# A change to a kernel

A Trainium2 kernel in raw Bass. Each change is traced through the code before it is run; then its result is given, and at the end why.

## The inputs

The reference program's inputs, by name, type and shape:

~~~text
L0_attn_x: float32 [8, 512, 128]
L0_attn_wq: float32 [128, 128]
L0_attn_bq: float32 [128]
L0_attn_wk: float32 [128, 128]
L0_attn_bk: float32 [128]
L0_attn_wv: float32 [128, 128]
L0_attn_bv: float32 [128]
L0_attn_wc: float32 [128, 128]
L0_attn_bc: float32 [128]
L0_ffn_router_w: float32 [8, 128]
L0_ffn_router_b: float32 [8]
L0_ffn_experts_inter: float32 [7, 128, 512]
L0_ffn_experts_out: float32 [7, 512, 128]
L1_attn_Wq: float32 [128, 128]
L1_attn_bq: float32 [128]
L1_attn_Wk: float32 [128, 128]
L1_attn_bk: float32 [128]
L1_attn_Wv: float32 [128, 128]
L1_attn_bv: float32 [128]
L1_attn_Wo: float32 [128, 128]
L1_attn_bo: float32 [128]
L1_ffn_signatures_raw: float32 [64, 128]
L1_ffn_knot_values: float32 [8]
L1_ffn_temperature: float32 [1]
L1_ffn_compress_w1: float32 [128, 32]
L1_ffn_compress_b1: float32 [32]
L1_ffn_compress_w2: float32 [32, 2]
L1_ffn_compress_b2: float32 [2]
L1_ffn_spline_w1: float32 [64, 2, 16]
L1_ffn_spline_b1: float32 [64, 16]
L1_ffn_spline_w2: float32 [64, 16, 1]
L1_ffn_spline_b2: float32 [64, 1]
L1_ffn_directions: float32 [64, 128]
L1_ffn_norm_gamma: float32 [128]
L1_ffn_norm_beta: float32 [128]
L1_ffn_output_scale: float32 [1]
L2_attn_Wq: float32 [128, 1024]
L2_attn_Wk: float32 [128, 1024]
L2_attn_Wv: float32 [128, 1024]
L2_attn_Wo: float32 [1024, 128]
L2_attn_bo: float32 [128]
L2_ffn_W: float32 [32, 128, 128]
L2_ffn_b: float32 [32, 128]
L2_ffn_ids: int32 [8]
L2_ffn_weights: float32 [8]
L3_attn_Wq: float32 [128, 128]
L3_attn_bq: float32 [128]
L3_attn_Wk: float32 [128, 128]
L3_attn_bk: float32 [128]
L3_attn_Wv: float32 [128, 128]
L3_attn_bv: float32 [128]
L3_ffn_gate_w: float32 [8, 128]
L3_ffn_w_up: float32 [8, 128, 512]
L3_ffn_w_down: float32 [8, 512, 128]
~~~

## The kernel

This version passes the check below. Parts that the changes do not touch are left out, as marked.

~~~python
from collections import namedtuple
from contextlib import ExitStack
import numpy as np
import concourse.bass as bass
import concourse.mybir as mybir
F32 = mybir.dt.float32
BF16 = mybir.dt.bfloat16
I32 = mybir.dt.int32
ALU = mybir.AluOpType
ACT = mybir.ActivationFunctionType
AX = mybir.AxisListType
P = 128
D = 128
B, L = 8, 512
TB = L // P
NT = B * TB
BT = 4
# ... lines 18 to 28 left out
    def free(self, ins):
        ins.then_inc(self.sem, 1)
        self.n += 1
# ... lines 32 to 35 left out
def semaphores(nc, names):
    for n in names.split():
        if n not in ALL_SEMS.made:
            ALL_SEMS.made[n] = ALL_SEMS.ctx.enter_context(nc.semaphore(n))
    return namedtuple("Semaphores", names)(*[ALL_SEMS.made[n] for n in names.split()])
# ... lines 41 to 46 left out
    def __init__(self, nc, ctx, G, s, tag, psum=None, n=1):
        sb = lambda name, shape, dt=F32: ctx.enter_context(nc.sbuf_tensor(f"{tag}_{name}", shape, dt))
        self.nc, self.G, self.s = nc, G, s
        self.n, self.tiles = n, n * TB
        self.xb = sb("xb", [P, self.tiles, D])
# ... lines 52 to 55 left out
        self.xn = sb("xn", [P, self.tiles, D])
# ... lines 57 to 69 left out
    def tile_statistics(self, dve, do, src, k=0):
        for t in range(k * TB, k * TB + TB):
            do.free(dve.bn_stats(self.stats[:, t, :], src[:, t, :]))
    def aggregate(self, dve, do, k=0):
# ... lines 74 to 79 left out
    def scale(self, dve, turn, src, dst, k=0):
        dve.wait_ge(self.s.rstd_ready, turn)
        for t in range(k * TB, k * TB + TB):
            dve.tensor_scalar(dst[:, t, :], src[:, t, :], self.mv[:, t, 0:1], self.rstd[:, t:t + 1],
                              ALU.subtract, ALU.mult).then_inc(self.s.xn_ready, 1)
# ... lines 85 to 105 left out
    sb = lambda n, shape, dt=F32: ctx.enter_context(nc.sbuf_tensor(n, shape, dt))
    G = Shared()
    G.x, G.minus_half = sb("x", [P, NT + TB, D]), sb("minus_half", [P, TB])
    G.ident, G.ident16 = sb("ident", [P, P]), sb("ident16", [P, P], BF16)
    G.WcT, G.bcomb = sb("WcT", [D, D]), sb("bcomb", [P, D])
    G.M, G.gateT = sb("M", [D, KINDS, D]), sb("gateT", [D, KINDS])
    G.route = sb("route", [D, KINDS + NCT + COMP_H])
    G.table = sb("table", [NCT, T_ALL])
    G.knots, G.inv_temp, G.out_scale = sb("knots", [P, KINDS]), sb("inv_temp", [P, 1]), sb("out_scale", [P, 1])
    G.cb1, G.cw2, G.cb2 = sb("cb1", [P, COMP_H]), sb("cw2", [P, 2, COMP_H]), sb("cb2", [P, 2])
    G.half_gamma, G.half_beta, G.desc = sb("half_gamma", [P, D]), sb("half_beta", [P, D]), sb("desc", [P, KINDS])
# ... lines 117 to 136 left out
            def _(act):
                load_linear(act)
                load_spline(act)
                load_segment(act)
                act.wait_ge(linear.gate_loaded, 16)
                act.wait_ge(segment.seg_loaded, 128)
# ... lines 143 to 158 left out
            def _(pe):
                pe.wait_ge(s.made, 1)
                turn_adapters(pe)
                multiply_linear(pe)
            @block.vector
            def _(dve):
                combine_adapters(dve)
                make_signatures(dve)
                copy_linear(dve)
# ... lines 168 to 174 left out
            def _(sp):
                for q in range(4):
                    sp.dma_start(out.rearrange("b (t p) d -> p (b t) d", p=P)[
                        :, q * NT // 4:(q + 1) * NT // 4, :],
                        G.x[:, q * NT // 4:(q + 1) * NT // 4, :]).then_inc(s.stored, 16)
                sp.wait_ge(s.stored, 64)
# ... lines 181 to 199 left out
        do = Chain(dve, s.sum_chain)
# ... lines 201 to 217 left out
        N = Norm(nc, ctx, G, s, tag, n=NB)
# ... lines 219 to 235 left out
                def _(pool):
                    N.gpsimd(pool)
                @block.scalar
                def _(act):
                    N.scalar(act)
# ... lines 241 to 270 left out
    E, I = up.shape[0], up.shape[1]
# ... lines 272 to 295 left out
    G.before = ctx.enter_context(nc.sbuf_tensor("before", [P, KINDS, KINDS], F32))
# ... lines 297 to 300 left out
        pool.affine_select(out=G.before[:], in_=G.before[:], compare_op=ALU.is_gt, fill=0.0, base=0,
                           pattern=[[1, KINDS], [-1, KINDS]], channel_multiplier=0
                           ).then_inc(s.before_made, 1)
# ... lines 304 to 309 left out
        sb = lambda n, shape, dt=F32: ctx.enter_context(nc.sbuf_tensor(f"{tag}_{n}", shape, dt))
# ... lines 311 to 313 left out
        N = Norm(nc, ctx, G, s, tag, [psT[:]], n=NB)
# ... lines 315 to 361 left out
                def _(pool):
                    N.gpsimd(pool)
                @block.scalar
                def _(act):
                    N.scalar(act)
                    act.wait_ge(s.shifted, 1)
                    act.activation(probs[:], probs[:], ACT.Exp).then_inc(s.exp_ready, 1)
# ... lines 369 to 386 left out
    sb = lambda n, shape, dt=F32: ctx.enter_context(nc.sbuf_tensor(n, shape, dt))
    G.routerT, G.router_b = sb("routerT", [D, KINDS]), sb("router_b", [P, KINDS])
    G.upto, G.ones = sb("upto", [P, P]), sb("ones", [P, P])
    G.batch_no = sb("batch_no", [P, NT])
# ... lines 391 to 397 left out
        pool.affine_select(out=G.upto[:], in_=G.ones[:], compare_op=ALU.is_ge, fill=0.0, base=0,
                           pattern=[[1, P]], channel_multiplier=-1).then_inc(s.upto_made, 1)
# ... lines 400 to 405 left out
    I = inp["L0_ffn_experts_inter"].shape[2]
# ... lines 407 to 409 left out
        sb = lambda n, shape, dt=F32: ctx.enter_context(nc.sbuf_tensor(f"{tag}_{n}", shape, dt))
# ... lines 411 to 454 left out
                    def _(pool):
                        N.gpsimd(pool)
                    @block.scalar
                    def _(act):
                        N.scalar(act)
                        act.wait_ge(s.xnT_ready, NB)
                        act.activation(xnT_all[:, bass.ds(b * (NB * L), NB * L)], N.xnT[:], ACT.Copy).then_inc(s.a_chain, 1)
                        act.wait_ge(s.shifted, 1)
                        act.activation(probs[:], probs[:], ACT.Exp).then_inc(s.exp_ready, 1)
# ... lines 464 to 546 left out
                    def _(sp):
                        for e in range(E):
                            sp.dma_start(weight[:, e, :], rows_dram[e, bass.ds(b * L, L)].partition_broadcast(P)
                                         ).then_inc(s.weights_here, 16)
                        sp.wait_ge(s.weights_here, 16 * E)
                    @block.scalar
                    def _(act):
                        act.activation(xm[:], xnT_all[:, bass.ds(b * L, L)], ACT.Copy).then_inc(s.x_here, 1)
                        act.wait_ge(s.hidden_used, E * C)
                        act.activation(sumT[:], sumT_ps[:], ACT.Copy).then_inc(s.sumT_ready, 1)
# ... lines 557 to 596 left out
    sb = lambda n, shape, dt=F32: ctx.enter_context(nc.sbuf_tensor(n, shape, dt))
    G.seg_w = {n: sb(f"seg_{n}", [D, D]) for n in ("wq", "wk", "wv", "wc")}
    G.seg_bq, G.seg_bk = sb("seg_bq", [D, 1]), sb("seg_bk", [D, 1])
    G.seg_bv, G.seg_bc = sb("seg_bv", [P, D]), sb("seg_bc", [P, D])
    G.seg_P = sb("seg_P", [P, SB, TB, P])
# ... lines 602 to 613 left out
def segment_attention(nc, G, tag):
    SEG = 32
    NS = L // SEG
    ST = P // SEG
    SCALE = float(np.float32(1.0) / np.sqrt(np.float32(8)))
    with ExitStack() as ctx:
        sb = lambda n, shape, dt=F32: ctx.enter_context(nc.sbuf_tensor(f"{tag}_{n}", shape, dt))
        pb = lambda n: [ctx.enter_context(nc.psum_tensor(f"{tag}_ps_{n}{j}", [P, 512], F32)) for j in range(SB)]
# ... lines 622 to 624 left out
        N = Norm(nc, ctx, G, s, tag, [x[:] for x in k_ps], n=SB)
# ... lines 626 to 628 left out
        pT = sb("pT", [P, SB, TB, SEG])
# ... lines 630 to 634 left out
        with nc.Fori(0, B // SB) as b:
            with nc.Block() as block:
                @block.vector
                def _(dve):
# ... lines 639 to 666 left out
                    for j in batches:
# ... lines 668 to 672 left out
                        for i in range(ST):
                            rows = slice(i * SEG, (i + 1) * SEG)
# ... lines 675 to 701 left out
                def _(pool):
                    N.gpsimd(pool)
# ... lines 704 to 766 left out
T_ALL = T_DIR + D
def spline_prepare(nc, own, G, inp):
# ... lines 769 to 787 left out
    def make(pool):
        pool.iota(G.desc[:], pattern=[[-1, KINDS]], base=KINDS, channel_multiplier=0,
                  allow_small_or_imprecise_dtypes=True).then_inc(s.desc_made, 1)
        pool.wait_ge(s.desc_made, 1)
    def signatures(dve):
        do = Chain(dve, s.sp_chain)
# ... lines 794 to 813 left out
def spline_ffn(nc, G, tag):
    NR = KINDS + NCT + COMP_H
    with ExitStack() as ctx:
        sb = lambda n, shape, dt=F32: ctx.enter_context(nc.sbuf_tensor(f"{tag}_{n}", shape, dt))
# ... lines 818 to 828 left out
                    def _(dve):
                        do = Chain(dve, s.v_chain)
                        N.vector(dve, do, b)
                        dve.wait_ge(s.xn_ready, WT)
                        do(dve.tensor_copy(xn_all[:, tiles, :], N.xn[:]))
                    @block.gpsimd
                    def _(pool):
                        N.gpsimd(pool)
                    @block.scalar
                    def _(act):
                        N.scalar(act)
                        for k in range(NB):
                            act.wait_ge(s.route_psum, k + 1)
                            act.activation(route[:, bass.ds(b * WT + k * TB, TB), :], r_ps[k % 2][:, :, 0:NR], ACT.Copy
                                           ).then_inc(s.a_chain, 1)
# ... lines 844 to 856 left out
        with ExitStack() as own:
            so = lambda n, shape, dt=F32: own.enter_context(nc.sbuf_tensor(f"{tag}_{n}", shape, dt))
# ... lines 859 to 928 left out
        with ExitStack() as own:
            so = lambda n, shape, dt=F32: own.enter_context(nc.sbuf_tensor(f"{tag}_{n}", shape, dt))
# ... lines 931 to 935 left out
            rows, xnb, cb = so("rows", [P, WT, T_ALL]), so("xnb", [P, WT, D]), so("cb", [P, WT, 2])
# ... lines 937 to 967 left out
                    def _(pool):
                        N.gpsimd(pool)
# ... lines 970 to 999 left out
H, W8 = 16, 8
LANE = 64
SHIFT = 6 * W8
PRODUCTS = (("h", "h"), ("h", "m"), ("m", "h"), ("h", "l"), ("l", "h"), ("m", "m"))
def narrow_prepare(nc, ctx, G, inp, k):
    sb = lambda n, shape, dt=F32: ctx.enter_context(nc.sbuf_tensor(f"n{k}_{n}", shape, dt))
    R = f"L{k}_attn_"
    G.nw = sb("w", [D, 3 * D])
    G.nb = sb("b", [P, 3 * D])
# ... lines 1009 to 1011 left out
        G.nwo, G.nbo = sb("wo", [D, D]), sb("bo", [P, D])
        G.rope = sb("rope", [P, 2, TB, W8 // 2])
        loads += [(G.nwo[:], inp[R + "Wo"]), (G.nbo[:], row_layout(inp[R + "bo"])), (G.rope[:], inp["rope"])]
    G.lanes = [sb(f"lanes{i}", [P, TB, 2 * H, LANE], BF16) for i in range(2)]
    G.v_pad = [sb(f"v_pad{i}", [P, TB, H, 32]) for i in range(2)]
# ... lines 1017 to 1020 left out
            def _(sp):
                for to, of in loads:
                    sp.dma_start(to, of).then_inc(s.nw_loaded, 16)
                sp.wait_ge(s.nw_loaded, 16 * len(loads))
            @block.gpsimd
            def _(pool):
                do = Chain(pool, s.lanes_cleared)
                do.free(pool.memset(G.v_pad[0][:], 0.0))
                do(pool.memset(G.v_pad[1][:], 0.0))
                for i in range(2):
                    do(pool.memset(G.v_pad[i][:, :, :, W8], 1.0))
            @block.vector
            def _(dve):
                do = Chain(dve, s.lanes_set)
                do.free(dve.memset(G.lanes[0][:], 0.0))
                do(dve.memset(G.lanes[1][:], 0.0))
                for i in range(2):
                    do(dve.memset(G.lanes[i][:, :, H:, SHIFT:SHIFT + 3], 1.0))
        clear(nc, s)
def narrow_attention(nc, G, k, tag):
    once = k == 1
    QH = 4
    LAG = 2
    PLAG = 2
    HEADS = BT * H
    PAIRS = HEADS // 2
    SCALE = float(np.float32(1.0) / np.sqrt(np.float32(W8)))
    UNITS = HEADS * TB
    NA = 2 if once else 3
    BY_DVE = 3
    NP = 4
    NL, NF = 3, 3
    with ExitStack() as ctx:
        sb = lambda n, shape, dt=F32: ctx.enter_context(nc.sbuf_tensor(f"{tag}_{n}", shape, dt))
        pb = lambda n, shape, dt=F32: ctx.enter_context(nc.psum_tensor(f"{tag}_ps_{n}", shape, dt))
# ... lines 1056 to 1060 left out
        sa = [pb(f"a{i}", [P, 512]) for i in range(NA)]
        st = [pb(f"t{i}", [P, 512]) for i in range(2)]
        lanesT_ps = pb("lanesT", [P, 2, L], BF16)
        shifted_ps = pb("shiftedT", [P, 2, L], BF16) if once else None
        o_ps, ot_ps = pb("o", [P, L]), pb("ot", [P, TB, P])
        ot_flat = ot_ps[:].rearrange("p t k -> p (t k)")
        N = Norm(nc, ctx, G, s, tag, [ot_flat])
# ... lines 1068 to 1071 left out
        neg_max = sb("neg_max", [P, UNITS])
        pT = sb("pT", [P, NP, L])
# ... lines 1074 to 1080 left out
        rows = [x[:].rearrange("p t h c -> p (t h) c") for x in G.lanes]
# ... lines 1082 to 1086 left out
        def norm_T(pe, j):
# ... lines 1088 to 1150 left out
        def copy_v(pool, do, j, buf):
            pool.wait_ge(s.qkv_added, TB * (j + 1))
            if j:
                pool.wait_ge(s.pv_done, TB * H * j)
            do(pool.tensor_copy(G.v_pad[buf][:, :, :, 0:W8], qkv[:, :, 2 * H:, :]))
            pool.engine_nop().then_inc(s.v_ready, 1)
# ... lines 1157 to 1165 left out
        def copy_xnT(act, j):
            act.wait_ge(s.xnT_psum, j + 1)
            if j:
                act.wait_ge(s.qkv_psum, TB * j)
            act.activation(N.xnT[:], ot_flat, ACT.Copy).then_inc(s.xnT_ready, 1)
        with nc.Block() as block:
            @block.tensor
            def _(pe):
                norm_T(pe, 0)
                for t in range(TB):
                    qkv_product(pe, 0, t, True)
# ... lines 1177 to 1189 left out
            def _(pool):
                do = Chain(pool, s.p_chain)
                reciprocal_std(pool, 0)
                copy_v(pool, do, 0, 0)
                copy_high(pool, do, 0, 0, 0)
                copy_high(pool, do, 0, 0, 1)
            @block.scalar
            def _(act):
                copy_xnT(act, 0)
        clear(nc, s)
        with nc.Fori(0, B // BT) as b:
            tiles_of = lambda j: bass.ds(b * (BT * TB) + j * TB, TB)
            with nc.Block() as block:
                @block.tensor
                def _(pe):
                    def lanes_T(g):
                        if g:
                            pe.wait_ge(s.lanesT_ready, g)
                        j, pair = divmod(g, H // 2)
# ... lines 1209 to 1220 left out
                    def scores(n):
# ... lines 1222 to 1238 left out
                    def by_keys(n):
                        h, kt = divmod(n, TB)
# ... lines 1241 to 1254 left out
                    def product(n):
                        h, kt = divmod(n, TB)
# ... lines 1257 to 1261 left out
                        at = 32 * (h % QH)
# ... lines 1263 to 1281 left out
                    def output(j):
# ... lines 1283 to 1327 left out
                def _(dve):
# ... lines 1329 to 1336 left out
                    def maximum(n):
                        dve.wait_ge(s.score_psum, n + 1)
                        dve.tensor_reduce(neg_max[:, n:n + 1], sa[n % NA][:], AX.X, ALU.max, negate=True
                                          ).then_inc(s.max_ready, 1)
# ... lines 1341 to 1348 left out
                    def divide(q):
# ... lines 1350 to 1353 left out
                        at = q % (H // QH) * QH
# ... lines 1355 to 1358 left out
                    def add_to_x(j):
# ... lines 1360 to 1414 left out
                def _(pool):
                    do = Chain(pool, s.p_chain)
                    def normalise_first(h):
# ... lines 1418 to 1421 left out
                        pool.engine_nop().then_inc(s.rest_ready, 1)
                    for h in range(HEADS):
# ... lines 1424 to 1432 left out
                        if once:
                            pool.wait_ge(s.max_ready, TB * (h + 1))
                            part = lambda i: G.lanes[j % 2][:, :, r, SHIFT + i]
# ... lines 1436 to 1440 left out
                            pool.wait_ge(s.p_chain, do.n)
                            pool.engine_nop().then_inc(s.shift_ready, 1)
# ... lines 1443 to 1445 left out
                def _(act):
# ... lines 1447 to 1451 left out
                    def first_exp(n):
                        act.wait_ge(s.max_ready, n + 1)
                        if n >= NF * TB:
                            act.wait_ge(s.keys_psum, TB * (n // TB - NF + 1))
                        act.activation(first[:, n // TB % NF, n % TB, :], sa[n % NA][:], ACT.Exp,
                                       bias=neg_max[:, n:n + 1], accum_out=sum1[:, n:n + 1]).then_inc(s.first_ready, 1)
                    def probs(n):
                        act.wait_ge(s.keys_psum, n + 1)
                        if n >= NP:
                            act.wait_ge(s.pv_done, n - NP + 1)
                        act.activation(pT[:, n % NP, :], st[n % 2][:], ACT.Exp).then_inc(s.probs_ready, 1)
                    def copy_sums(q):
                        act.wait_ge(s.pv_done, TB * QH * (q + 1))
                        if q:
                            act.wait_ge(s.sumsT_psum, q)
                        act.activation(oT[:], o_ps[:], ACT.Copy).then_inc(s.sums_ready, 1)
                    def copy_heads(j):
# ... lines 1469 to 1471 left out
                        act.activation(aoT[:], ot_flat, ACT.Copy).then_inc(s.aoT_ready, 1)
# ... lines 1473 to 1477 left out
                    for h in range(HEADS):
                        j, r = divmod(h, H)
                        for i in range(TB):
                            probs(TB * h + i)
                            if not once and h + LAG < HEADS:
                                first_exp(TB * (h + LAG) + i)
                            if i == PLAG - 1 and h % QH == 0 and h:
                                copy_sums(h // QH - 1)
                            if i == 2 and once and h + 1 < HEADS:
                                copy_shifted(h + 1)
                        if once and j and r == 1:
                            copy_heads(j - 1)
                        if r == 3:
                            copy_xnT(act, j)
                    copy_sums(HEADS // QH - 1)
                    if once:
# ... lines 1494 to 1510 stand in the diff
                for n, w in G.ww.items():
                    sp.dma_start(w[:], inp["L2_attn_" + n]).then_inc(s.ww_loaded, 16)
                sp.dma_start(G.wwo[:], inp["L2_attn_Wo"].rearrange("(c p) d -> p c d", p=P)).then_inc(s.ww_loaded, 16)
                sp.dma_start(G.wbo[:], row_layout(inp["L2_attn_bo"])).then_inc(s.ww_loaded, 16)
# ... lines 1515 to 1544 stand in the diff
        o_ps = [pb(f"o{i}", [P, 512]) for i in range(2)]
        acc_ps, misc = pb("acc", [P, 512]), pb("misc", [P, 512])
# ... lines 1547 to 1554 stand in the diff
            if j:
                act.wait_ge(s.k_psum, PB * j)
                act.wait_ge(s.v_psum, 2 * TB * j)
            act.activation(xnT[buf][:], misc[:], ACT.Copy).then_inc(s.xnT_ready, 1)
        def v_product(pe, n, buf):
            t, half = n % (2 * TB) // 2, n % 2
            pe.matmul(misc[:], xnT[buf][:, t * P:(t + 1) * P], G.ww["Wv"][:, half * 512:(half + 1) * 512],
                      start=True, stop=True).then_inc(s.v_psum, 1)
# ... lines 1563 to 1569 stand in the diff
            @block.tensor
            def _(pe):
                N.tensor(pe)
                pe.wait_ge(s.xnT_ready, 1)
                for n in range(2 * TB):
                    if n:
                        pe.wait_ge(s.v_copied, n)
                    v_product(pe, n, 0)
            @block.vector
            def _(dve):
                do = Chain(dve, s.v_chain)
                do(dve.tensor_copy(N.xb[:], G.x[:, 0:TB, :]))
                N.tile_statistics(dve, do, N.xb)
                N.aggregate(dve, do)
                N.scale(dve, 1, N.xb, N.xn)
                for n in range(2 * TB):
                    copy_v(dve, n, 0)
            @block.gpsimd
            def _(pool):
                N.gpsimd(pool)
            @block.scalar
            def _(act):
                copy_xnT(act, 0, 0)
# ... lines 1593 to 1656 stand in the diff
                        if j and pair == 0:
                            pe.wait_ge(s.out_ready, j)
                        pe.matmul(acc_ps[:], G.wwo[:, pair, :], pairT[:, g % 2, :], start=(pair == 0),
# ... lines 1660 to 1711 stand in the diff
                def _(dve):
# ... lines 1713 to 1733 stand in the diff
                        dve.wait_ge(s.outT_psum, j + 1)
# ... lines 1735 to 1809 stand in the diff
                    def copy_out(j):
                        act.wait_ge(s.acc_done, PB * (j + 1))
# ... lines 1812 to 1837 stand in the diff
ALL = ("ffn0", "attn0", "ffn0", "ffn1", "attn1", "ffn1", "ffn2", "attn2", "ffn2", "ffn3", "attn3", "ffn3")
def program(nc, inp, out, stages=ALL):
    with ExitStack() as ctx:
        ALL_SEMS.ctx, ALL_SEMS.made = ctx, {}
        G = setup(nc, ctx, inp)
        for n, stage in enumerate(stages):
            tag = f"s{n}"
            if stage == "ffn0":
                capacity_experts_ffn(nc, G, inp, tag)
            elif stage == "attn0":
                segment_attention(nc, G, tag)
            elif stage == "ffn1":
                spline_ffn(nc, G, tag)
            elif stage in ("attn1", "attn3"):
# ... lines 1852 to 1890 left out
~~~

## The check

Each version is built for the chip and then run in the instruction-level simulator with its race detector on. The run must end, and the outputs must be finite and agree with the reference within bounds. A version can fail by a data race, a semaphore race, a deadlock, NaN or inf, wrong values, a read of memory that it has not written, or a refusal by the build. The simulator fills memory that was never written with NaN and refuses most reads of bytes that still belong to an earlier tile.

## Change 1, to the kernel above

~~~diff
--- before.py
+++ after.py
@@ -1494,17 +1494,17 @@
                         copy_heads(BT - 1)
             clear(nc, s)
 WH = 64
-PLACE_ROW = 64
+NS = 2
 def wide_prepare(nc, ctx, G, inp):
     sb = lambda n, shape, dt=F32: ctx.enter_context(nc.sbuf_tensor(f"w_{n}", shape, dt))
     I = H * WH
     G.ww = {n: sb(n, [D, I]) for n in ("Wq", "Wk", "Wv")}
     G.wwo, G.wbo = sb("wo", [P, I // P, D]), sb("bo", [P, D])
-    G.q_side = [sb(f"q_side{i}", [P, L]) for i in range(4)]
-    G.k_side = [sb(f"k_side{i}", [P, L]) for i in range(4)]
-    G.hide = sb("hide", [P, P], BF16)
+    G.alibi = sb("alibi", [P, H, L])
+    slopes = (np.float32(1.0) / np.float32((2.0 ** 8) ** (1.0 / H)) ** np.arange(1, H + 1, dtype=np.float32))
     with ExitStack() as own:
-        s = semaphores(nc, "ww_loaded sides_ready")
+        s = semaphores(nc, "ww_loaded distance_ready alibi_ready")
+        distance = own.enter_context(nc.sbuf_tensor("w_distance", [P, L], F32))
         with nc.Block() as block:
             @block.sync
             def _(sp):
@@ -1515,30 +1515,32 @@
                 sp.wait_ge(s.ww_loaded, 80)
             @block.gpsimd
             def _(pool):
-                do = Chain(pool, s.sides_ready)
-                for t in G.q_side + G.k_side:
-                    do.free(pool.memset(t[:], 0.0))
-                do(pool.memset(G.hide[:], 0.0))
-                for t in G.k_side:
-                    do(pool.iota(t[PLACE_ROW:PLACE_ROW + 1, :], pattern=[[1, L]], base=0, channel_multiplier=0,
-                                 allow_small_or_imprecise_dtypes=True))
-                do(pool.affine_select(out=G.hide[:], in_=G.hide[:], compare_op=ALU.is_ge, fill=-1e30, base=0,
-                                      pattern=[[-1, P]], channel_multiplier=1))
+                do = Chain(pool, s.distance_ready)
+                do(pool.iota(distance[:], pattern=[[-1, L]], base=(TB - 1) * P, channel_multiplier=1,
+                             allow_small_or_imprecise_dtypes=True))
+                do(pool.affine_select(out=distance[:], in_=distance[:], compare_op=ALU.is_ge, fill=-1e30,
+                                      base=(TB - 1) * P, pattern=[[-1, L]], channel_multiplier=1))
+            @block.vector
+            def _(dve):
+                dve.wait_ge(s.distance_ready, 2)
+                for h in range(H):
+                    dve.tensor_scalar(G.alibi[:, h, :], distance[:], float(slopes[h]), None, ALU.mult
+                                      ).then_inc(s.alibi_ready, 1)
+                dve.wait_ge(s.alibi_ready, H)
         clear(nc, s)
 def wide_attention(nc, G, tag):
     SCALE = float(WH) ** -0.5
-    slopes = (np.float32(1.0) / np.float32((2.0 ** 8) ** (1.0 / H)) ** np.arange(1, H + 1, dtype=np.float32))
     LAG = 2
-    HEADS, PAIRS, PB = BT * H, BT * H // 2, H // 2
-    UNITS = HEADS * TB
-    NS = 4
-    NF, NP = 3, 3
-    V_PERIODS = (6, 8, 10, 12)
+    PB = H // 2
+    PAIRS = BT * PB
+    PU = 2 * TB
+    UNITS = PAIRS * PU
+    NF, NP = 3, 8
     with ExitStack() as ctx:
         sb = lambda n, shape, dt=F32: ctx.enter_context(nc.sbuf_tensor(f"{tag}_{n}", shape, dt))
         pb = lambda n, shape, dt=F32: ctx.enter_context(nc.psum_tensor(f"{tag}_ps_{n}", shape, dt))
         s = semaphores(nc, "v_chain p_chain var_ready rstd_ready xn_ready xnT_psum xnT_ready v_psum v_copied q_psum "
-                       "q_ready k_psum k_ready slope_set score_psum max_ready first_ready normal_ready keys_psum "
+                       "q_ready k_psum k_ready score_psum max_ready first_ready inverse_ready normal_ready keys_psum "
                        "probs_ready pv_done pair_ready acc_done out_ready outT_psum x_added")
         sa = [pb(f"a{i}", [P, 512]) for i in range(2)]
         st = [pb(f"t{i}", [P, 512]) for i in range(2)]
@@ -1547,8 +1549,10 @@
         N = Norm(nc, ctx, G, s, tag, [misc[:]])
         xnT = [N.xnT, sb("xnT1", [P, L])]
         vw = [sb(f"v{i}", [P, TB, H * WH]) for i in range(2)]
-        neg_max, total, rec = sb("neg_max", [P, UNITS]), sb("total", [P, UNITS]), sb("rec", [P, HEADS, TB])
-        e, pT = sb("e", [P, NF, TB, L]), sb("pT", [P, NP, L])
+        q_side = [sb(f"q_side{i}", [P, L]) for i in range(NS)]
+        k_side = [sb(f"k_side{i}", [P, L]) for i in range(NS)]
+        neg_max, total, rec = sb("neg_max", [P, UNITS]), sb("total", [P, UNITS]), sb("rec", [P, UNITS])
+        e, pT = sb("e", [P, NF, PU, L]), sb("pT", [P, NP, L])
         pairT, outT, t1 = sb("pairT", [P, 2, L]), sb("outT", [D, L]), sb("t1", [P, TB, D])
         def copy_xnT(act, j, buf):
             act.wait_ge(s.xnT_psum, j + 1)
@@ -1563,7 +1567,7 @@
         def copy_v(dve, n, buf):
             dve.wait_ge(s.v_psum, n + 1)
             if n >= 2 * TB:
-                dve.wait_ge(s.pv_done, TB * H * (n // (2 * TB)))
+                dve.wait_ge(s.pv_done, PU * PB * (n // (2 * TB)))
             t, half = n % (2 * TB) // 2, n % 2
             dve.tensor_copy(vw[buf][:, t, half * 512:(half + 1) * 512], misc[:]).then_inc(s.v_copied, 1)
         with nc.Block() as block:
@@ -1593,64 +1597,66 @@
         clear(nc, s)
         with nc.Fori(0, B // BT) as b:
             tiles_of = lambda j: bass.ds(b * (BT * TB) + j * TB, TB)
+            width = lambda t: (t + 1) * P
             with nc.Block() as block:
                 @block.tensor
                 def _(pe):
                     def project_q(g):
                         j, pair = divmod(g, PB)
-                        h = 2 * g
+                        jp, r = divmod(g - LAG - 2, PB)
                         if g:
-                            pe.wait_ge(s.k_ready, h)
-                        period = h - 3
-                        jp, r = divmod(period - 1, H)
-                        if r == 2 and jp > 0:
-                            pe.wait_ge(s.x_added, jp)
-                        if r == 4:
-                            pe.wait_ge(s.xnT_ready, jp + 1)
-                        if r in V_PERIODS:
-                            pe.wait_ge(s.v_copied, 2 * TB * jp + 2 * V_PERIODS.index(r) + 2)
-                        if j:
+                            pe.wait_ge(s.k_ready, g)
+                        if g >= LAG + 2:
+                            if r == 1 and jp:
+                                pe.wait_ge(s.x_added, jp)
+                            if r == 3:
+                                pe.wait_ge(s.xnT_ready, jp + 1)
+                            if r >= 4:
+                                pe.wait_ge(s.v_copied, 2 * TB * jp + 2 * (r - 4) + 2)
+                        if j and pair == 0:
                             pe.wait_ge(s.xnT_ready, j)
                         pe.matmul(misc[:], G.ww["Wq"][:, pair * P:(pair + 1) * P], xnT[j % 2][:], start=True, stop=True
                                   ).then_inc(s.q_psum, 1)
                     def project_k(g):
-                        pe.wait_ge(s.q_ready, 2 * g + 2)
                         j, pair = divmod(g, PB)
+                        pe.wait_ge(s.q_ready, g + 1)
                         pe.matmul(misc[:], G.ww["Wk"][:, pair * P:(pair + 1) * P], xnT[j % 2][:], start=True, stop=True
                                   ).then_inc(s.k_psum, 1)
-                    def scores(n):
-                        h, t = divmod(n, TB)
-                        pe.wait_ge(s.q_ready, h + 1)
-                        pe.wait_ge(s.k_ready, h + 1)
-                        pe.wait_ge(s.slope_set, h + 1)
-                        if n >= 2:
-                            pe.wait_ge(s.first_ready, n - 1)
-                        now, w = slice(t * P, (t + 1) * P), (t + 1) * P
-                        pe.matmul(sa[n % 2][:, 0:w], G.q_side[h % NS][:, now], G.k_side[h % NS][:, 0:w],
-                                  start=True, stop=False)
-                        pe.matmul(sa[n % 2][:, now], G.ident16[:], G.hide[:], start=False, stop=True
-                                  ).then_inc(s.score_psum, 1)
-                    def by_keys(n):
-                        h, kt = divmod(n, TB)
-                        pe.wait_ge(s.normal_ready, TB * (h + 1))
-                        if n >= 2:
-                            pe.wait_ge(s.probs_ready, n - 1)
-                        for t in range(kt, TB):
-                            last = pe.transpose(st[n % 2][:, t * P:(t + 1) * P], e[:, h % NF, t, kt * P:(kt + 1) * P],
-                                                G.ident[:])
-                        last.then_inc(s.keys_psum, 1)
-                    def product(n):
-                        h, kt = divmod(n, TB)
-                        pe.wait_ge(s.probs_ready, n + 1)
-                        g = h // 2
-                        if g >= 2 and h % 2 == 0 and kt == 0:
+                    def scores(g, t):
+                        pe.wait_ge(s.q_ready, g + 1)
+                        pe.wait_ge(s.k_ready, g + 1)
+                        for a in range(2):
+                            n = PU * g + 2 * t + a
+                            if n >= 2:
+                                pe.wait_ge(s.max_ready, n - 1)
+                            rows = slice(a * WH, (a + 1) * WH)
+                            pe.matmul(sa[a][:, 0:width(t)], q_side[g % NS][rows, t * P:(t + 1) * P],
+                                      k_side[g % NS][rows, 0:width(t)], start=True, stop=True
+                                      ).then_inc(s.score_psum, 1)
+                    def by_keys(g, kt):
+                        if kt == 0:
+                            pe.wait_ge(s.normal_ready, PU * (g + 1))
+                        for a in range(2):
+                            n = PU * g + 2 * kt + a
+                            if n >= 2:
+                                pe.wait_ge(s.probs_ready, n - 1)
+                            for t in range(kt, TB):
+                                last = pe.transpose(st[a][:, t * P:(t + 1) * P], e[:, g % NF, 2 * t + a, kt * P:(kt + 1) * P],
+                                                    G.ident[:])
+                            last.then_inc(s.keys_psum, 1)
+                    def products(g, kt):
+                        j, pair = divmod(g, PB)
+                        pe.wait_ge(s.probs_ready, PU * g + 2 * kt + 2)
+                        if g >= 2 and kt == 0:
                             pe.wait_ge(s.pair_ready, g - 1)
-                        if n and n % (TB * H) == 0:
-                            pe.wait_ge(s.v_copied, 2 * TB * (h // H))
-                        on, at = slice(kt * P, L), WH * (h % 2)
-                        c = (h % H) * WH
-                        pe.matmul(o_ps[g % 2][at:at + WH, on], vw[h // H % 2][:, kt, c:c + WH], pT[:, n % NP, on],
-                                  start=(kt == 0), stop=(kt == TB - 1)).then_inc(s.pv_done, 1)
+                        if j and pair == 0 and kt == 0:
+                            pe.wait_ge(s.v_copied, 2 * TB * j)
+                        on = slice(kt * P, L)
+                        for a in range(2):
+                            c = (2 * pair + a) * WH
+                            pe.matmul(o_ps[g % 2][a * WH:(a + 1) * WH, on], vw[j % 2][:, kt, c:c + WH],
+                                      pT[:, (PU * g + 2 * kt + a) % NP, on],
+                                      start=(kt == 0), stop=(kt == TB - 1)).then_inc(s.pv_done, 1)
                     def output(g):
                         pe.wait_ge(s.pair_ready, g + 1)
                         j, pair = divmod(g, PB)
@@ -1660,52 +1666,51 @@
                                   stop=(pair == PB - 1)).then_inc(s.acc_done, 1)
                     def out_T(j):
                         pe.wait_ge(s.out_ready, j + 1)
-                        pe.wait_ge(s.k_ready, min(HEADS, H * (j + 1) + 4))
+                        pe.wait_ge(s.k_ready, min(PAIRS, PB * (j + 1) + LAG + 3))
                         for t in range(TB):
                             last = pe.transpose(misc[:, t * P:(t + 1) * P], outT[:, t * P:(t + 1) * P], G.ident[:])
                         last.then_inc(s.outT_psum, 1)
                     def norm_T(j):
                         pe.wait_ge(s.xn_ready, TB * (j + 1))
-                        pe.wait_ge(s.k_ready, H * j + 8)
+                        pe.wait_ge(s.k_ready, PB * j + 3 + LAG + 2)
                         for t in range(TB):
                             last = pe.transpose(misc[:, t * P:(t + 1) * P], N.xn[:, t, :], G.ident[:])
                         last.then_inc(s.xnT_psum, 1)
-                    project_q(0)
-                    project_k(0)
-                    for i in range(TB):
-                        scores(i)
-                    project_q(1)
-                    project_k(1)
-                    for i in range(TB, LAG * TB):
-                        scores(i)
-                    for h in range(HEADS):
-                        j, r = divmod(h, H)
-                        n = TB * h
+                    for g in range(LAG + 1):
+                        project_q(g)
+                        project_k(g)
+                        if g < LAG:
+                            for t in range(TB):
+                                scores(g, t)
+                    for g in range(PAIRS):
+                        j, r = divmod(g, PB)
                         for i in range(TB):
-                            by_keys(n + i)
-                            if h + LAG < HEADS:
-                                scores(n + LAG * TB + i)
-                            if n + i:
-                                product(n + i - 1)
-                            if i == 0 and h % 2 == 1 and (h + 3) // 2 < PAIRS:
-                                project_q((h + 3) // 2)
-                            if i == 2 and h % 2 == 1 and (h + 3) // 2 < PAIRS:
-                                project_k((h + 3) // 2)
-                            if i == 1 and h % 2 == 1 and h > 1:
-                                output((h - 3) // 2)
-                            if r in V_PERIODS and i in (0, 2):
-                                v = 2 * V_PERIODS.index(r) + i // 2
-                                if i:
-                                    pe.wait_ge(s.v_copied, 2 * TB * j + v)
+                            by_keys(g, i)
+                            if g + LAG < PAIRS:
+                                scores(g + LAG, i)
+                            if i:
+                                products(g, i - 1)
+                            elif g:
+                                products(g - 1, TB - 1)
+                            if i == 0 and g + LAG + 1 < PAIRS:
+                                project_q(g + LAG + 1)
+                            if i == 1 and g + LAG + 1 < PAIRS:
+                                project_k(g + LAG + 1)
+                            if i == 2 and g:
+                                output(g - 1)
+                            if i == 2 and r == 1 and j:
+                                out_T(j - 1)
+                            if i == 2 and r == 3:
+                                norm_T(j)
+                            if i >= 2 and r >= 4:
+                                v = 2 * TB * j + 2 * (r - 4) + i - 2
+                                if i == 2:
+                                    pe.wait_ge(s.xnT_ready, j + 1)
+                                    pe.wait_ge(s.k_ready, min(PAIRS, g + LAG + 2))
                                 else:
-                                    pe.wait_ge(s.k_ready, min(HEADS, H * j + r + 4 - r % 2))
-                                    pe.wait_ge(s.xnT_ready, j + 1)
-                                v_product(pe, 2 * TB * j + v, (j + 1) % 2)
-                        if j and r == 2:
-                            out_T(j - 1)
-                        if r == 4:
-                            norm_T(j)
-                    product(UNITS - 1)
+                                    pe.wait_ge(s.v_copied, v)
+                                v_product(pe, v, (j + 1) % 2)
+                    products(PAIRS - 1, TB - 1)
                     output(PAIRS - 1)
                     out_T(BT - 1)
                 @block.vector
@@ -1713,21 +1718,29 @@
                     do = Chain(dve, s.v_chain)
                     def copy_k(g):
                         dve.wait_ge(s.k_psum, g + 1)
-                        for i in range(2):
-                            h = 2 * g + i
-                            if h >= NS:
-                                dve.wait_ge(s.score_psum, TB * (h - NS + 1))
-                            dve.tensor_copy(G.k_side[h % NS][0:WH, :], misc[i * WH:(i + 1) * WH, :]).then_inc(s.k_ready, 1)
-                    def maximum(n):
-                        dve.wait_ge(s.score_psum, n + 1)
-                        dve.tensor_reduce(neg_max[:, n:n + 1], sa[n % 2][:, 0:(n % TB + 1) * P], AX.X, ALU.max,
-                                          negate=True).then_inc(s.max_ready, 1)
-                    def normalise_probs(h):
-                        dve.wait_ge(s.first_ready, TB * (h + 1))
-                        do(dve.reciprocal(rec[:, h, :], total[:, TB * h:TB * h + TB]))
-                        for t in range(TB):
-                            part = e[:, h % NF, t, 0:(t + 1) * P]
-                            dve.tensor_scalar(part, part, rec[:, h, t:t + 1], None, ALU.mult).then_inc(s.normal_ready, 1)
+                        if g >= NS:
+                            dve.wait_ge(s.score_psum, PU * (g - NS + 1))
+                        dve.tensor_copy(k_side[g % NS][:], misc[:]).then_inc(s.k_ready, 1)
+                    def bias_and_maximum(g, t):
+                        if g >= NF and t == 0:
+                            dve.wait_ge(s.keys_psum, PU * (g - NF + 1))
+                        for a in range(2):
+                            n = PU * g + 2 * t + a
+                            h = 2 * (g % PB) + a
+                            dve.wait_ge(s.score_psum, n + 1)
+                            dve.tensor_tensor_reduce(e[:, g % NF, 2 * t + a, 0:width(t)], sa[a][:, 0:width(t)],
+                                                     G.alibi[:, h, (TB - 1 - t) * P:L], -1.0, 3e38, ALU.add, ALU.min,
+                                                     neg_max[:, n:n + 1]).then_inc(s.max_ready, 1)
+                    def invert(g):
+                        dve.wait_ge(s.first_ready, PU * (g + 1))
+                        n = PU * g
+                        dve.reciprocal(rec[:, n:n + PU], total[:, n:n + PU]).then_inc(s.inverse_ready, 1)
+                        dve.wait_ge(s.inverse_ready, g + 1)
+                    def normalise_probs(g, t):
+                        for a in range(2):
+                            n = PU * g + 2 * t + a
+                            part = e[:, g % NF, 2 * t + a, 0:width(t)]
+                            dve.tensor_scalar(part, part, rec[:, n:n + 1], None, ALU.mult).then_inc(s.normal_ready, 1)
                     def add_to_x(j):
                         x = G.x[:, tiles_of(j), :]
                         do(dve.tensor_tensor(t1[:], x, G.wbo[:].unsqueeze(1).to_broadcast([P, TB, D]), ALU.add))
@@ -1735,75 +1748,67 @@
                         dve.tensor_tensor(x, misc[:].rearrange("p (t d) -> p t d", d=D), t1[:], ALU.add
                                           ).then_inc(s.x_added, 1)
                         dve.wait_ge(s.x_added, j + 1)
-                    copy_k(0)
-                    for i in range(TB):
-                        maximum(i)
-                    copy_k(1)
-                    for i in range(TB, LAG * TB):
-                        maximum(i)
-                    normalise_probs(0)
-                    for h in range(HEADS):
-                        j, r = divmod(h, H)
-                        if h + 1 < HEADS:
-                            normalise_probs(h + 1)
+                    for g in range(LAG + 1):
+                        copy_k(g)
+                        if g < LAG:
+                            for t in range(TB):
+                                bias_and_maximum(g, t)
+                    invert(0)
+                    for t in range(TB):
+                        normalise_probs(0, t)
+                    for g in range(PAIRS):
+                        j, r = divmod(g, PB)
                         for i in range(TB):
-                            if h + LAG < HEADS:
-                                maximum(TB * (h + LAG) + i)
-                            if i == 2 and h % 2 == 1 and (h + 3) // 2 < PAIRS:
-                                copy_k((h + 3) // 2)
-                            if r == 0 and i == 1:
+                            if g + LAG < PAIRS:
+                                bias_and_maximum(g + LAG, i)
+                            if g + 1 < PAIRS:
+                                if i == 0:
+                                    invert(g + 1)
+                                normalise_probs(g + 1, i)
+                            if i == 1 and g + LAG + 1 < PAIRS:
+                                copy_k(g + LAG + 1)
+                            if i == 2 and r == 1 and j:
+                                add_to_x(j - 1)
+                            if i >= 2 and r >= 4:
+                                copy_v(dve, 2 * TB * (j + 1) + 2 * (r - 4) + i - 2 - 2 * TB, (j + 1) % 2)
+                            if i == 3 and r == 1:
                                 do(dve.tensor_copy(N.xb[:], G.x[:, tiles_of(j + 1), :]))
-                            if r == 0 and i == 3:
                                 N.tile_statistics(dve, do, N.xb)
-                            if r == 1 and i == 3:
+                            if i == 0 and r == 2:
                                 N.aggregate(dve, do)
-                            if r in V_PERIODS and i in (0, 2):
-                                copy_v(dve, 2 * TB * j + 2 * V_PERIODS.index(r) + i // 2, (j + 1) % 2)
-                        if r == 3:
-                            if j:
-                                dve.wait_ge(s.xnT_psum, j)
-                            N.scale(dve, j + 1, N.xb, N.xn)
-                        if j and r == 2:
-                            add_to_x(j - 1)
+                            if i == 2 and r == 2:
+                                if j:
+                                    dve.wait_ge(s.xnT_psum, j)
+                                N.scale(dve, j + 1, N.xb, N.xn)
                     add_to_x(BT - 1)
                 @block.gpsimd
                 def _(pool):
-                    do = Chain(pool, s.p_chain)
-                    for h in range(HEADS):
-                        j, r = divmod(h, H)
-                        if r == 5:
-                            N.gpsimd(pool, j + 1)
-                            pool.wait_ge(s.rstd_ready, j + 1)
-                        if h >= NS:
-                            pool.wait_ge(s.score_psum, TB * (h - NS + 1))
-                        do(pool.memset(G.q_side[h % NS][PLACE_ROW:PLACE_ROW + 1, :], -float(slopes[r])))
-                        pool.engine_nop().then_inc(s.slope_set, 1)
+                    for j in range(BT):
+                        N.gpsimd(pool, j + 1)
                 @block.scalar
                 def _(act):
                     def copy_q(g):
                         act.wait_ge(s.q_psum, g + 1)
-                        for i in range(2):
-                            h = 2 * g + i
-                            if h >= NS:
-                                act.wait_ge(s.score_psum, TB * (h - NS + 1))
-                            act.activation(G.q_side[h % NS][0:WH, :], misc[i * WH:(i + 1) * WH, :], ACT.Copy,
-                                           scale=SCALE).then_inc(s.q_ready, 1)
-                    def exps(n):
-                        h, t = divmod(n, TB)
-                        act.wait_ge(s.max_ready, n + 1)
-                        if h >= NF:
-                            act.wait_ge(s.keys_psum, TB * (h - NF + 1))
-                        w = (t + 1) * P
-                        act.activation(e[:, h % NF, t, 0:w], sa[n % 2][:, 0:w], ACT.Exp, bias=neg_max[:, n:n + 1],
-                                       accum_out=total[:, n:n + 1]).then_inc(s.first_ready, 1)
-                    def copy_probs(n):
-                        act.wait_ge(s.keys_psum, n + 1)
-                        if n >= NP:
-                            act.wait_ge(s.pv_done, n - NP + 1)
-                        on = slice(n % TB * P, L)
-                        act.activation(pT[:, n % NP, on], st[n % 2][:, on], ACT.Copy).then_inc(s.probs_ready, 1)
+                        if g >= NS:
+                            act.wait_ge(s.score_psum, PU * (g - NS + 1))
+                        act.activation(q_side[g % NS][:], misc[:], ACT.Copy, scale=SCALE).then_inc(s.q_ready, 1)
+                    def exps(g, t):
+                        for a in range(2):
+                            n = PU * g + 2 * t + a
+                            act.wait_ge(s.max_ready, n + 1)
+                            part = e[:, g % NF, 2 * t + a, 0:width(t)]
+                            act.activation(part, part, ACT.Exp, bias=neg_max[:, n:n + 1], scale=-1.0,
+                                           accum_out=total[:, n:n + 1]).then_inc(s.first_ready, 1)
+                    def copy_probs(g, kt):
+                        for a in range(2):
+                            n = PU * g + 2 * kt + a
+                            act.wait_ge(s.keys_psum, n + 1)
+                            if n >= NP:
+                                act.wait_ge(s.pv_done, n - NP + 1)
+                            on = slice(kt * P, L)
+                            act.activation(pT[:, n % NP, on], st[a][:, on], ACT.Copy).then_inc(s.probs_ready, 1)
                     def copy_pair(g):
-                        act.wait_ge(s.pv_done, TB * 2 * (g + 1))
+                        act.wait_ge(s.pv_done, PU * (g + 1))
                         if g >= 2:
                             act.wait_ge(s.acc_done, g - 1)
                         act.activation(pairT[:, g % 2, :], o_ps[g % 2][:], ACT.Copy).then_inc(s.pair_ready, 1)
@@ -1812,26 +1817,25 @@
                         if j:
                             act.wait_ge(s.outT_psum, j)
                         act.activation(outT[:], acc_ps[:], ACT.Copy).then_inc(s.out_ready, 1)
-                    copy_q(0)
-                    for i in range(TB):
-                        exps(i)
-                    copy_q(1)
-                    for i in range(TB, LAG * TB):
-                        exps(i)
-                    for h in range(HEADS):
-                        j, r = divmod(h, H)
+                    for g in range(LAG + 1):
+                        copy_q(g)
+                        if g < LAG:
+                            for t in range(TB):
+                                exps(g, t)
+                    for g in range(PAIRS):
+                        j, r = divmod(g, PB)
                         for i in range(TB):
-                            copy_probs(TB * h + i)
-                            if h + LAG < HEADS:
-                                exps(TB * (h + LAG) + i)
-                            if i == 0 and h % 2 == 1 and (h + 3) // 2 < PAIRS:
-                                copy_q((h + 3) // 2)
-                            if i == 1 and h % 2 == 0 and h:
-                                copy_pair(h // 2 - 1)
-                        if j and r == 1:
-                            copy_out(j - 1)
-                        if r == 4:
-                            copy_xnT(act, j, (j + 1) % 2)
+                            copy_probs(g, i)
+                            if g + LAG < PAIRS:
+                                exps(g + LAG, i)
+                            if i == 0 and g + LAG + 1 < PAIRS:
+                                copy_q(g + LAG + 1)
+                            if i == 1 and g:
+                                copy_pair(g - 1)
+                            if i == 2 and r == 0 and j:
+                                copy_out(j - 1)
+                            if i == 2 and r == 3:
+                                copy_xnT(act, j, (j + 1) % 2)
                     copy_pair(PAIRS - 1)
                     copy_out(BT - 1)
             clear(nc, s)
~~~

### Trace

1. Hunks in order.
 - Prepare: `PLACE_ROW`, global `G.q_side`, `G.k_side` and `G.hide` go. `G.alibi` [P,16,512] and `w_distance` come, with semaphores `distance_ready` and `alibi_ready`; Pool builds the distances and DVE scales them.
 - Constants: `NS` 4→2, `NP` 3→8, unit = (pair, t, head a), `PU` = 8, `PAIRS` = 32, `UNITS` = 256.
 - Buffers: local `q_side`/`k_side`, `rec` [P,256], `e` [P,3,8,512], `pT` [P,8,512]; `inverse_ready` replaces `slope_set`.
 - `copy_v`: the `pv_done` threshold is renamed.
 - PE: projections, scores, transposes, products and the use of `misc` are rescheduled per pair; the `V_PERIODS` waits go.
 - DVE: fused bias and minimum into `e`, `invert`, `normalise_probs`, and a new place for `copy_v`.
 - Pool: norm only. ACT: exp in place in `e`, plus the copies.

2. Bias values. The iota gives 384 + p − c. For block t the slice starts at c = (3−t)·128, so column k reads p + 128t − k, the distance from key to query. The slice width is 128(t+1), equal to `width(t)`. Times the slope, this differs from the old −slope·k only by a constant per row, which softmax removes. The fill −1e30 stands where k exceeds the query, as `hide` did. DVE waits `distance_ready` 2, matching two `do` calls, and all 16 slices of `G.alibi` are written.

3. `tensor_tensor_reduce` has one PSUM input and one SBUF input, which the Trainium skill's PSUM page permits (at most one tensor input from PSUM). With scale −1 and min, `e` holds −(score+bias) and `neg_max` holds −max. `activation(..., scale=-1.0, bias=neg_max)` then gives exp(score+bias−max). Masked entries become exp of a huge negative number, 0. Signs agree.

4. Are score buffers reused too early? The write of unit n waits `max_ready` n−1, so unit n−2 in the same bank has been reduced. For g=2, `copy_q` and `copy_k` wait `score_psum` 8, all of pair 0, before they rewrite side 0. Heads a=0 and a=1 use rows 0:64 and 64:128 but separate banks `sa[0]` and `sa[1]`, so two row tiles do not share a bank. Closed.

5. `e`: the bias for g=3 waits `keys_psum` 8, the last transpose of pair 0. The exp waits `max_ready` n+1. `invert(g)` waits `first_ready` 8(g+1) before any normalise of g. `by_keys` waits `normal_ready` 8(g+1). `pT`: unit 8 waits `pv_done` 1, the product that read slot 0. `o_ps`: the two heads write partitions 0:64 and 64:128, different quadrants, so each `start` clears only its own bits. These close.

6. Next batch. At j=0, r=3, `norm_T(0)` waits `k_ready` 7; the loop at g=3 has issued `project_k(6)`, giving 7. `xnT[1]` is written and `project_q(8)` at g=5 waits `xnT_ready` 1. `out_T(0)` at g=9 waits `k_ready` min(32,13)=13; `project_k(12)` gives 13. At j=3 of the second outer trip the xb copy reads tiles 32 to 35, inside `G.x` with NT+TB=36. `copy_out(0)` at g=8, i=2 waits `acc_done` 8, given by `output(7)` at g=8, i=2, which needs `pair_ready` 8 from i=1. No cycle appears.

7. `misc` is one PSUM bank shared by q, k, norm, v and output transposes. Does each PE write follow the copy of its predecessor? Middle trip g=5 (j=0, r=5): `project_q(8)` has g−LAG−2 = 4, so jp=0, r=4, and waits `v_copied` 2, which covers v=0 and 1 from g=4. Then `project_k(8)` waits `q_ready` 9, and v=2 waits `k_ready` 9. v=3 waits `v_copied` 3. Complete here.

8. Last trips. The guard `if i == 0 and g + LAG + 1 < PAIRS` is false from g=29, since 29+3=32. The wait on the preceding v copy lives only inside `project_q`. Yet r is 5, 6, 7 for g = 29, 30, 31, and `if i >= 2 and r >= 4` still issues v = 26 to 31. At i=2 the waits are only `xnT_ready` 4 and `k_ready` min(32, ...) = 32, both already met. Does another wait cover the preceding copy?

9. g=29, i=2: v=26 overwrites `misc` holding v=25, copied by DVE at the end of g=28. PE has already issued `scores(31,1)`, which waits `max_ready` 249. That increment comes from `bias_and_maximum(31,0)`, queued on DVE after `copy_v(25)`. The VectorE queue is strict FIFO, and this later instruction leaves at least an indirect order. This place is not the decisive one.

10. g=30, i=2: v=28 overwrites v=27, issued at g=29, i=3. On DVE, g=29, i=3 runs `normalise_probs(30, 3)` and then `copy_v(dve, 27, 0)`. On PE, g=30 has `by_keys(30,0)` waiting `normal_ready` 248, met by `normalise_probs(30,3)`, which precedes that copy. No scores remain, because 30+2=32. `products` waits `probs_ready` and `pair_ready` from ACT; ACT's `copy_probs` waits only `keys_psum` and `pv_done`, and its exps have ended. `output(29)` waits `pair_ready` 30, again PE and ACT only. `v_product` itself contains no wait. So nothing PE has awaited implies `v_copied` 28.

11. PE may therefore write `misc[:]` for v=28 while DVE reads it for v=27, or before it reads. `copy_v(27)` waits `v_psum` 28, a lower bound that stays satisfied after v=28 raises the count to 29. It does not hold PE back. The same bank and all quadrants are involved, the cross-engine access that the Trainium skill's PSUM page says must be guarded per bank and quadrant.

12. g=31, i=2 repeats it: v=30 against `copy_v(29)`, behind `normal_ready` 256 from `normalise_probs(31,3)`, again queued before that copy. At the end, `out_T(3)` waits `out_ready` 4 and `k_ready` 32; `copy_v(31)` is ordered by neither. In the removed schedule the last v was at r=12, and the `normal_ready` waits of the last two heads stood behind the copy.

13. Space: `alibi` adds 32 KiB, `e` 24 KiB and `pT` 10 KiB, less 8 KiB of sides. Which other persistent tensors coexist is in omitted lines, so the total cannot be formed. No printed line shows a refusal.

14. Forecast: the arithmetic and steady-state handshakes agree, but the tail drops the wait carried by `project_q`. The unordered PE write and DVE read of `misc` at g=30 exists on every schedule as a missing ordering, so a data race should be reported first; wrong V values would only be its consequence.

Verdict before the run: it fails with a data race (chance of passing: 9 in 100).

### Result

The version failed with a data race.

~~~text
PsumBankConflict: PSUM bank conflict (core 0): PE WRITE(s7_ps_misc) and the earlier DVE READ(s7_ps_misc) both use PSUM bank 7, partitions 0-31, and nothing orders them: the earlier instruction is DVE instruction #3833 and engine PE is only synchronized with DVE instructions through #3832.
Prior Instruction I-13498 : DVE TensorCopy wait:S[pv_done]>=192 out=[dt.float32@s7_v0_set+1536:[[4096, 128], [1, 512]]] in=[dt.float32@s7_ps_misc_set:[[512, 128], [1, 512]]]  update:S[v_copied]++1
Current Instruction I-12245 :  PE Matmult wait:S[k_ready]>=32 out=[dt.float32@s7_ps_misc_set:[[512, 128], [1, 512]]] in=[dt.float32@w_Wv_set:[[1024, 128], [1, 512]], dt.float32@s7_xnT_set+256:[[512, 128], [1, 128]]] start_tensor_calc=True stop_tensor_calc=True tile_size=(128, 128) tile_position=(0, 0)  update:S[v_psum]++1
~~~

## Trying a fix

Step 10 found it: `pv_done` 192 and v0 offset 1536 identify `copy_v(27)`, DVE #3833; `k_ready` 32 and `xnT` offset 256 identify v=28. PE knows DVE only through #3832. The same gap precedes v=30 and `out_T(3)` (step 12), so all need `v_copied`.

~~~diff
--- before.py
+++ after.py
@@ -1668,4 +1668,5 @@
                         pe.wait_ge(s.out_ready, j + 1)
                         pe.wait_ge(s.k_ready, min(PAIRS, PB * (j + 1) + LAG + 3))
+                        pe.wait_ge(s.v_copied, 2 * TB * (j + 1))
                         for t in range(TB):
                             last = pe.transpose(misc[:, t * P:(t + 1) * P], outT[:, t * P:(t + 1) * P], G.ident[:])
@@ -1708,5 +1709,5 @@
                                     pe.wait_ge(s.xnT_ready, j + 1)
                                     pe.wait_ge(s.k_ready, min(PAIRS, g + LAG + 2))
-                                else:
+                                if v:
                                     pe.wait_ge(s.v_copied, v)
                                 v_product(pe, v, (j + 1) % 2)
~~~

Each v product now follows the copy of its predecessor, including v=26, 28 and 30, and `out_T(3)` follows `copy_v(31)` through count 32. DVE can reach each awaited copy using work PE issued earlier, so no cycle is added. For j=0 to 2 the count 8(j+1) is already reached through `project_q`. Space is unchanged. The remaining risk is a second fault hidden behind this race, in the trip's tail or in the numbers. Chance of passing: 86 in 100.

The patched version passed the check.

The pass bears out the cause. The patch cures the fault: each V product now waits for the preceding copy, and `out_T(3)` for the last. At places already ordered the counts only repeat an order and forbid nothing new. In the tail the patch gives up the unsafe overlap of copy and next write. The second hunk was not run alone, and the patched version was not run on a chip.

## Why change 1 failed

The deciding rule is the Trainium skill's on its PSUM page: accesses from two engines to one bank and quadrant need a semaphore between them. Up to g=28 that order came through `project_q(g + LAG + 1)`, whose guard is false from g=29. In the passing kernel `project_q(31)` at h=59 waited `v_copied` 30 before v=30 at h=60.

On a chip. The two accesses could collide, or the bank could be overwritten before v=27 is read; not run.

The trace in hindsight. The forecast was right. Step 10 decided it, with the exact pair and the last awaited `normal_ready` 248. Step 8 is false in "The wait on the preceding v copy lives only inside `project_q`": for i=3 the direct `pe.wait_ge(s.v_copied, v)` stands in `v_product`'s caller; only the i=2 predecessor depended on `project_q`. Step 12 named two further places, v=30 and `out_T(3)`, which the first message does not report; the patched version orders both. Its pass, with no buffer size changed, settles step 13's open space total for the build.

To carry over. When a shared PSUM bank's reuse wait sits inside a call with an end-of-loop guard, run the last trips where the guard is false and check that each remaining write to that bank is still ordered after the preceding copy, by a wait of its own or through a wait on a later compute instruction of the copying engine, as at v=26.
